# A change to a kernel

A Trainium2 kernel in raw Bass. Each change is traced through the code before it is run; then its result is given, and at the end why.

## The inputs

From the reference program:

~~~python
kernel_name = 'mk_conv_attn_hybrid_d2_conv_nhwc128_r2_56ab4b'
~~~

The reference program's inputs, by name, type and shape:

~~~text
x: float32 [2, 32, 32, 64]
L0_conv_w_qkv: float32 [64, 192]
L0_conv_b_qkv: float32 [192]
L0_conv_rpb: float32 [4, 13, 13]
L0_conv_w_proj: float32 [64, 64]
L0_conv_b_proj: float32 [64]
L1_attn_ln_weight: float32 [64]
L1_attn_ln_bias: float32 [64]
L1_ffn_ffn_w1: float32 [33, 19, 64, 256]
L1_ffn_ffn_b1: float32 [33, 19, 256]
L1_ffn_ffn_w2: float32 [33, 19, 256, 64]
L1_ffn_ffn_b2: float32 [33, 19, 64]
L1_ffn_wq: float32 [33, 19, 64, 64]
L1_ffn_wk: float32 [33, 19, 64, 64]
L1_ffn_wv: float32 [33, 19, 64, 64]
L1_ffn_wo: float32 [33, 19, 64, 64]
L1_ffn_attn_mask: bool [33, 19]
L1_ffn_ffn_mask: bool [33, 19]
~~~

## The kernel

This version passes the check below. Parts that the changes do not touch are left out, as marked.

~~~python
import concourse.bass as bass
from concourse import mybir
from concourse.alu_op_type import AluOpType as ALU
from contextlib import ExitStack
F32 = mybir.dt.float32
F32R = mybir.dt.float32r
I32 = mybir.dt.int32
U32 = mybir.dt.uint32
U8 = mybir.dt.uint8
ACT = mybir.ActivationFunctionType
AX = mybir.AxisListType
B, IMG, C = 2, 32, 64
N = IMG * IMG
NT = N // 128
NH, KW = 4, 7
HD = C // NH
RW = 2 * KW - 1
WIN = KW * IMG
OUTSIDE = 1.0e30
NB, NOPS = 33, 19
HID = 256
DEAD = 1000.0
FIRST, REST = {}, {}
# ... lines 24 to 31 left out
REC = {"w1": (0, HID), "w2": (HID, HID + 2 * C), "b1": (HID + 2 * C, HID + 2 * C + 2), "b2": (HID + 2 * C + 2, HID + 2 * C + 3)}
NREC = HID + 2 * C + 3
PAD = IMG
def laid_out(i):
# ... lines 36 to 39 left out
    def put(name, v):
        to, cols = (first, FIRST) if name in FIRST else (rest, REST)
        lo, hi = cols[name]
        to[:v.shape[0], lo:hi] = v.reshape(v.shape[0], hi - lo)
    def diagonal(w):
        w = w.reshape(C, -1, C)
        out = np.zeros((B, C, w.shape[1], B, C), np.float32)
        for b in range(B):
            out[b, :, :, b, :] = w
        return out.reshape(B * C, -1)
# ... lines 50 to 63 left out
    put("qkb", np.tile(i["L0_conv_b_qkv"][:2 * C].reshape(2, C).T, (B, 1)))
# ... lines 65 to 82 left out
def first_row(r):
    return min(max(r - KW // 2, 0), IMG - KW)
ROWS = 8
GROUPS = IMG // ROWS
LANES = ROWS * IMG
def slot(r, kr):
    return kr - r + (KW // 2 if r // ROWS < GROUPS - 1 else KW - 1)
SLOTS = max(slot(r, first_row(r) + KW - 1) for r in range(IMG)) + 1
def key_rows(g):
    for kr in range(IMG):
        qs = [q for q in range(ROWS * g, ROWS * g + ROWS) if first_row(q) <= kr < first_row(q) + KW]
        if qs:
            yield kr, qs[0], len(qs)
def build(nc, x_tok, x_chan, first, rest, rec, rpb, masks, wq, wk, wv, wo, out):
    ctx = ExitStack()
    with ctx:
        def sb(name, shape, dt=F32):
            return ctx.enter_context(nc.sbuf_tensor(name, shape, dt))
        def sem(name):
            return ctx.enter_context(nc.semaphore(name))
        sfirst = sb("sfirst", [128, FIRST["all"][1]])
        srest = sb("srest", [128, REST["all"][1]])
        def kc(name, rows=128):
            t, cols = (sfirst, FIRST) if name in FIRST else (srest, REST)
            lo, hi = cols[name]
            return t[0:rows, lo:hi]
# ... lines 109 to 138 left out
        mv = sb("mv", [128, NT * B, 2])
        sd = sb("sd", [128, 2, NT * B])
        rstd = sb("rstd", [128, NT * B])
# ... lines 142 to 149 left out
        cinv = sb("cinv", [128, B * NT])
        stage = sb("stage", [128, NREC])
        w1z = sb("w1z", [128, B, HID])
        live = sb("live", [128, NREC - HID])
        w2l = live[:, 0:2 * C].rearrange("p (k d) -> p k d", k=2)
        b1l = live[:, 2 * C:2 * C + 2]
        b2l = live[:, 2 * C + 2:2 * C + 3]
        aw = sb("aw", [128, 4, B, C])
        m8 = sb("m8", [1, 2, NB * NOPS], U8)
        mx8 = sb("mx8", [1, 8])
        ix8 = sb("ix8", [1, 8], U32)
# ... lines 161 to 170 left out
        a = gnT[:, :].rearrange("p (t b c) -> p t b c", **tokens)
        xn = kT[:, :].rearrange("p (t b c) -> p t b c", **tokens)
        flatp = prob[:, :, :].rearrange("p i w -> p (i w)")
        t2 = flatp[:, 0:N].rearrange("p (t b c) -> p t b c", **tokens)
        mf = flatp[0:1, N:N + 2 * NB * NOPS].rearrange("u (i n) -> u i n", i=2)
        xchan = flatp[:, 0:N]
        rawbias = sim1[:, 0:RW * IMG].rearrange("p (d k) -> p d k", d=RW)
        code = dinv[0:1, :, :, :, :].rearrange("u g b r w -> u (g b r w)")[:, 0:NOPS * NB]
        t1b = cen[:, :, :, :]
        y = vbd[:, NT:2 * NT, :, :]
        xc = vbd[:, 2 * NT:3 * NT, :, :].rearrange("p t b c -> p b t c")
        H = att[:, :]
# ... lines 183 to 186 left out
        PS = ctx.enter_context(nc.psum_tensor("PS", [128, 8 * 512], F32))
        def bank(i, n=1):
            return PS[:, 512 * i:512 * (i + n)]
        d_x, d_first, d_rest, d_xtok, d_rpb = sem("d_x"), sem("d_first"), sem("d_rest"), sem("d_xtok"), sem("d_rpb")
        d_mask, d_w, d_aw, d_out = sem("d_mask"), sem("d_w"), sem("d_aw"), sem("d_out")
        zeroed, held = sem("zeroed"), sem("held")
        pe_vb, pe_avg, pe_q, pe_k = sem("pe_vb"), sem("pe_avg"), sem("pe_q"), sem("pe_k")
        pe_s, pe_v, pe_rb, pe_pv, pe_pr = sem("pe_s"), sem("pe_v"), sem("pe_rb"), sem("pe_pv"), sem("pe_pr")
        pe_nT, pe_sim, pe_rB, pe_u, pe_y = sem("pe_nT"), sem("pe_sim"), sem("pe_rB"), sem("pe_u"), sem("pe_y")
        pe_hT, pe_row, pe_z, pe_h, pe_oT = sem("pe_hT"), sem("pe_row"), sem("pe_z"), sem("pe_h"), sem("pe_oT")
        pe_aqkv, pe_asc, pe_atr, pe_ao, pe_ay = sem("pe_aqkv"), sem("pe_asc"), sem("pe_atr"), sem("pe_ao"), sem("pe_ay")
        chain, dve_zero, dve_rs = sem("chain"), sem("dve_zero"), sem("dve_rs")
        dve_brow, dve_avg, dve_var, dve_gn, dve_tab, dve_qb = (sem("dve_brow"), sem("dve_avg"), sem("dve_var"),
                                                              sem("dve_gn"), sem("dve_tab"), sem("dve_qb"))
        dve_q, dve_s, dve_v, dve_t, dve_ri, dve_att, dve_t1 = (sem("dve_q"), sem("dve_s"), sem("dve_v"), sem("dve_t"),
                                                               sem("dve_ri"), sem("dve_att"), sem("dve_t1"))
        dve_ve0, dve_ve1, dve_xn, dve_xa, dve_dia, dve_r, dve_xc, dve_y, dve_h0 = (
            sem("dve_ve0"), sem("dve_ve1"), sem("dve_xn"), sem("dve_xa"), sem("dve_dia"), sem("dve_r"), sem("dve_xc"),
            sem("dve_y"), sem("dve_h0"))
        h_ready, decided, w_live, dve_z, dve_o = sem("h_ready"), sem("decided"), sem("w_live"), sem("dve_z"), sem("dve_o")
        dve_aqkv, dve_amx, dve_apn, dve_apt, dve_ao = (sem("dve_aqkv"), sem("dve_amx"), sem("dve_apn"), sem("dve_apt"),
                                                       sem("dve_ao"))
        act_sd, act_q, act_k, act_p, act_rb = sem("act_sd"), sem("act_q"), sem("act_k"), sem("act_p"), sem("act_rb")
        act_sqrt, act_xh, act_xa, act_e, act_f, act_us = (sem("act_sqrt"), sem("act_xh"), sem("act_xa"), sem("act_e"),
                                                          sem("act_f"), sem("act_us"))
        act_z, act_ap, act_root = sem("act_z"), sem("act_ap"), sem("act_root")
        pool_xb, pool_d, pool_xn, pool_t1b, pool_t2, pool_h0 = sem("pool_xb"), sem("pool_d"), sem("pool_xn"), sem("pool_t1b"), sem("pool_t2"), sem("pool_h0")
        pool_links, act_v = sem("pool_links"), sem("act_v")
        aw_v = [w.rearrange("s o c d -> (s o) c d") for w in (wq, wk, wv, wo)]
        NQ = 2
        HALF = N // NQ
        def pending(eng, reg):
            k = eng.snap(reg, min_val=0, max_val=4 * NB - 1)
            return k
        def hold(eng, s, value):
            eng.wait_ge(s, value)
            eng.sem_inc(held, 1)
        block = ctx.enter_context(nc.Block())
        @block.sync
        def _(sp):
            sp.dma_start(xchan[:, :], x_chan).then_inc(d_x, 16)
            sp.dma_start(sfirst[:, :], first).then_inc(d_first, 16)
            for h in range(NH):
                src = bass.AP(rpb.tensor, rpb.offset + h * (RW * RW + 2 * PAD) + PAD + (KW - 1) - (IMG - 1),
                              [[1, IMG], [RW, RW], [1, IMG]])
                sp.dma_start(rawbias[IMG * h:IMG * h + IMG, :, :], src).then_inc(d_rpb, 16)
            sp.dma_start(srest[:, :], rest).then_inc(d_rest, 16)
            sp.dma_start(xtok[:, :, :, :], x_tok).then_inc(d_xtok, 16)
            sp.dma_start(m8[:, :, :], masks).then_inc(d_mask, 16)
            n = sp.alloc_register("sp_n")
            nf = sp.alloc_register("sp_nf")
            na = sp.alloc_register("sp_na")
            for r in (n, nf, na):
                sp.reg_mov(r, 0)
            key = sp.alloc_register("sp_key")
            sp.wait_ge(decided, 1)
            sp.reg_load(key, ctl[0:1, 0:1])
            with sp.While(lambda: sp.snap(key) < 4 * NB):
                k = pending(sp, key)
                op = sp.value_load(ix8[0:1, 0:1], min_val=0, max_val=NOPS - 1)
                row = sp.snap((k // 4) * NOPS + op, min_val=0, max_val=NB * NOPS - 1)
                with sp.If(k % 2 == 1):
                    sp.wait_ge(pe_ay, sp.snap(na) * NQ + 1)
                    for i in range(4):
                        for b in range(B):
                            sp.dma_start(aw[C * b:C * b + C, i, b, :],
                                         aw_v[i][bass.ds(row, 1), :, :].rearrange("u c d -> (u c) d")).then_inc(d_aw, 16)
                    sp.reg_add(na, na, 1)
                with sp.If((k // 2) % 2 == 1):
                    sp.wait_ge(w_live, sp.snap(nf) + 1)
                    sp.dma_start(stage[:, :], rec[bass.ds(row, 1), :, :].rearrange("u p w -> (u p) w")).then_inc(d_w, 16)
                    sp.reg_add(nf, nf, 1)
                sp.reg_add(n, n, 1)
                hold(sp, decided, sp.snap(n) + 1)
                sp.reg_load(key, ctl[0:1, 0:1])
            for j in range(NQ):
                sp.wait_ge(dve_o, j + 1)
                sp.dma_start(out[:, 4 * j:4 * j + 4, :, :], cen[:, 4 * j:4 * j + 4, :, :]).then_inc(d_out, 16)
            sp.wait_ge(d_out, 16 * NQ)
        @block.gpsimd
        def _(pool):
            made = [0]
            def then(ins):
                made[0] += 1
                ins.then_inc(pool_links, 1)
                pool.wait_ge(pool_links, made[0])
            nc.gpsimd.memset(qbd[C:2 * C, :, 0, :, :], 0.0).then_inc(zeroed, 1)
            pool.wait_ge(zeroed, 1)
            nc.gpsimd.memset(vbd[:, :, :, :], 0.0).then_inc(zeroed, 1)
            pool.wait_ge(zeroed, 2)
            nc.gpsimd.memset(w1z[:, :, :], 0.0)
            nc.gpsimd.memset(aw[:, :, :, :], 0.0)
# ... lines 279 to 284 left out
            nc.gpsimd.tensor_tensor(xtok[:, :, :, :].rearrange("p t b c -> p (t b) c"),
                                    xtok[:, :, :, :].rearrange("p t b c -> p (t b) c"),
                                    brow[:, :].unsqueeze(1).broadcast_to([128, NT * B, C]), ALU.add).then_inc(pool_xb, 1)
            def diagonals(g):
                pool.wait_ge(dve_ri, g + 1)
                if g >= 2:
                    pool.wait_ge(pe_rb, g - 1)
                for b in range(B):
                    ins = nc.gpsimd.tensor_tensor(
                        dinv[:, g % 2, b, :, :],
                        kc("eye32").unsqueeze(1).broadcast_to([128, ROWS, IMG]),
                        prinv[:, ROWS * g:ROWS * g + ROWS, b].unsqueeze(2).broadcast_to([128, ROWS, IMG]), ALU.mult)
                ins.then_inc(pool_d, 1)
            def norm1(g):
                cols = slice(4 * g, 4 * g + 4)
                last = g == GROUPS - 1
                pool.wait_ge(dve_rs, g + 1)
                if not last:
                    then(nc.gpsimd.tensor_tensor(rs[:, 2:4, cols], rs[:, 0:2, cols],
                                                 minus_half[:, 0:1].unsqueeze(2).broadcast_to([128, 2, 4]), ALU.pow))
                else:
                    pool.wait_ge(dve_xn, 1)
                wide = [128, 4, C]
                flat = "p t b c -> p (t b) c"
                then(nc.gpsimd.tensor_tensor(cen[:, 2 * g:2 * g + 2, :, :].rearrange(flat), t1[:, 2 * g:2 * g + 2, :, :].rearrange(flat),
                                             mv[:, cols, 0].unsqueeze(2).broadcast_to(wide), ALU.subtract))
                nc.gpsimd.tensor_tensor(a[:, 2 * g:2 * g + 2, :, :].rearrange(flat), cen[:, 2 * g:2 * g + 2, :, :].rearrange(flat),
                                        rs[:, 2, cols].unsqueeze(2).broadcast_to(wide), ALU.mult)
                if not last:
                    twice = [128, 4, 2, C]
                    nc.gpsimd.tensor_tensor(xn2[:, 2 * g:2 * g + 2, :, :].rearrange("p t b (k c) -> p (t b) k c", k=2),
                                            cen[:, 2 * g:2 * g + 2, :, :].rearrange(flat).unsqueeze(2).broadcast_to(twice),
                                            rs[:, 3, cols].unsqueeze(2).unsqueeze(3).broadcast_to(twice), ALU.mult)
                pool.drain()
                pool.sem_inc(pool_xn, 1)
            diagonals(0)
            diagonals(1)
# ... lines 322 to 327 left out
            nc.gpsimd.tensor_tensor(t1b[:, :, :, :].rearrange("p t b c -> p (t b) c"), t1[:, :, :, :].rearrange("p t b c -> p (t b) c"),
                                    kc("lnb").unsqueeze(1).broadcast_to([128, NT * B, C]), ALU.add).then_inc(pool_t1b, 1)
            wide = [128, NT // 2, C]
            def half(j):
                return slice(4 * j, 4 * j + 4), slice(4 * B * j, 4 * B * j + 4 * B, B)
            def inverse_root(n, cols):
                pool.wait_ge(dve_ve0, n)
                then(nc.gpsimd.tensor_tensor(rstd[:, cols], sd[:, 0, cols], minus_half[:, 0:1].broadcast_to([128, NT // 2]), ALU.pow))
            for j in range(NQ):
                t, cols = half(j)
                inverse_root(2 * j + 1, cols)
                of = y[:, t, 0, :]
                then(nc.gpsimd.tensor_tensor(of, of, mv[:, cols, 0].unsqueeze(2).broadcast_to(wide), ALU.subtract))
                then(nc.gpsimd.tensor_tensor(of, of, rstd[:, cols].unsqueeze(2).broadcast_to(wide), ALU.mult))
                then(nc.gpsimd.tensor_tensor(of, of, kc("lnw").unsqueeze(1).broadcast_to(wide), ALU.mult))
                nc.gpsimd.tensor_tensor(t2[:, t, 0, :], of, t1b[:, t, 0, :], ALU.add).then_inc(pool_t2, 1)
                inverse_root(2 * j + 2, cols)
                pool.wait_ge(pool_t2, j + 1)
                then(nc.gpsimd.tensor_tensor(of, t2[:, t, 0, :], mv[:, cols, 0].unsqueeze(2).broadcast_to(wide), ALU.subtract))
                nc.gpsimd.tensor_tensor(xn[:, t, 0, :], of, rstd[:, cols].unsqueeze(2).broadcast_to(wide), ALU.mult).then_inc(pool_h0, 1)
        @block.tensor
        def _(pe):
            pe.sem_inc(pe_ay, 1)
            pe.wait_ge(d_first, 16)
            pe.wait_ge(dve_avg, 1)
            nc.tensor.matmul(bank(2)[:, 0:1], kc("pairavg"), gmv[:, 0:1], start=True, stop=True).then_inc(pe_avg, 1)
            pe.wait_ge(dve_avg, 2)
            nc.tensor.matmul(bank(2)[:, 1:2], kc("pairavg"), gtmp[:, 1:2], start=True, stop=True).then_inc(pe_avg, 1)
            for j in range(NQ):
                pe.wait_ge(dve_gn, j + 1)
                cols = gnT[:, HALF * j:HALF * j + HALF]
                nc.tensor.matmul(bank(4 + j), wqkv[:, 0, :], cols,
                                 start=True, stop=True).then_inc(pe_q, 1)
                nc.tensor.matmul(bank(6 + j), wqkv[:, 1, :], cols,
                                 start=True, stop=True).then_inc(pe_k, 1)
            def values(r):
                for h in range(NH):
                    ins = nc.tensor.matmul(bank(0, 2)[IMG * h:IMG * h + IMG, IMG * r:IMG * r + IMG],
                                           gnT[:, IMG * r:IMG * r + IMG],
                                           wqkv[:, 2, :].rearrange("p (b c) -> p b c", b=B)[:, :, HD * h:HD * h + HD],
                                           start=True, stop=True)
                if r % 16 == 15:
                    ins.then_inc(pe_v, 1)
            RING = (2, 3, 7)
            def scores(r):
                if r >= len(RING):
                    pe.wait_ge(dve_s, B * (r - len(RING) + 1))
                elif r == 2:
                    pe.wait_ge(act_k, 2)
                for b in range(B):
                    ins = nc.tensor.matmul(bank(RING[r % 3])[:, 256 * b:256 * b + WIN],
                                           qbd[:, r, b, :, :].rearrange("p h w -> p (h w)"),
                                           kT[:, IMG * first_row(r):IMG * first_row(r) + WIN],
                                           start=True, stop=True)
                ins.then_inc(pe_s, 1)
            def norms(g):
                pe.wait_ge(pool_d, g + 1)
                if g >= 1:
                    pe.wait_ge(dve_t1, g)
                    pe.wait_ge(act_rb, g)
                for b in range(B):
                    ins = nc.tensor.matmul(bank(6)[C * b:C * b + C, 0:LANES], kc("vmask")[:, 0:C],
                                           dinv[:, g % 2, b, :, :].rearrange("p r w -> p (r w)"), start=True, stop=True)
                ins.then_inc(pe_rb, 1)
# ... lines 392 to 405 left out
            def project(g):
                pe.wait_ge(dve_att, g + 1)
                pe.wait_ge(act_rb, g + 1)
                for t in (2 * g, 2 * g + 1):
                    ins = nc.tensor.matmul(bank(6)[:, LANES + 128 * (t % 2):LANES + 128 * (t % 2) + 128],
                                           att[:, 128 * t:128 * t + 128], wpr, start=True, stop=True)
                ins.then_inc(pe_pr, 1)
            def normal_tokens(j):
                if j == 0:
                    pe.wait_ge(pool_xn, 2)
                else:
                    pe.wait_ge(pool_xn, 3)
                    pe.wait_ge(dve_xn, 1)
                for b in range(B):
                    for t in range(4 * j, 4 * j + 4):
                        to = bank(b) if j == 0 else bank(7 - b)
                        ins = nc.tensor.transpose(to[:, 128 * (t % 4):128 * (t % 4) + 128], xn2[:, t, b, :], ident)
                    ins.then_inc(pe_nT, 1)
# ... lines 424 to 426 left out
            for r in range(IMG // 2):
                values(r)
            pe.wait_ge(zeroed, 2)
            pe.wait_ge(dve_zero, 1)
            pe.wait_ge(dve_gn, NQ)
# ... lines 432 to 474 left out
            def similarities(b, m):
                i = NT * b + m
                if m == 0:
                    pe.wait_ge(dve_xa, B + b + 1)
                    pe.wait_ge(act_xa, B + b + 1)
                if i >= 2:
                    pe.wait_ge(act_e, i - 1)
                for part, lhs in enumerate((xh, xl)):
                    for j in range(NQ):
                        ins = nc.tensor.matmul(bank(2 + 2 * (i % 2) + j), lhs[:, b, 128 * m:128 * m + 128],
                                               xa[:, b, HALF * j:HALF * j + HALF], start=part == 0, stop=part == 1)
                ins.then_inc(pe_sim, 1)
            def row_norms(b, j):
                pe.wait_ge(dve_dia, NQ * b + j + 1)
                if b == 1:
                    pe.wait_ge(act_e, B * NT)
                nc.tensor.matmul(bank(2 * b + j), kc("ones"), dia[:, 4 * j:4 * j + 4, :].rearrange("p t n -> p (t n)"),
                                 start=True, stop=True).then_inc(pe_rB, 1)
# ... lines 493 to 506 left out
            def to_tokens(b, j, to):
                pe.wait_ge(act_us, NQ * b + j + 1)
                for t in range(4 * j, 4 * j + 4):
                    ins = nc.tensor.matmul(to[:, C * t:C * t + C], us[:, b, 128 * t:128 * t + 128], kc("fold"),
                                           start=True, stop=True)
                ins.then_inc(pe_y, 1)
# ... lines 513 to 540 left out
            for j in range(NQ):
                pe.wait_ge(pool_h0, j + 1)
                pe.wait_ge(dve_h0, j + 1)
                for t in range(4 * j, 4 * j + 4):
# ... lines 545 to 547 left out
            def decide_row(count):
                pe.wait_ge(h_ready, count)
                nc.tensor.transpose(bank(1)[0:1, 0:C], H[0:C, 0:1], ident[0:C, 0:C]).then_inc(pe_row, 1)
# ... lines 551 to 557 left out
            with pe.While(lambda: pe.snap(key) < 4 * NB):
                k = pending(pe, key)
                with pe.If(k % 2 == 1):
# ... lines 561 to 570 left out
                    ins.then_inc(pe_aqkv, 1)
                    pe.wait_ge(dve_aqkv, done + 1)
                    for u in range(B * NT):
                        b, t = u // NT, u % NT
                        if u:
                            pe.wait_ge(act_ap, done * (B * NT) + u)
                        for j in range(NQ):
                            ins = nc.tensor.matmul(bank(j), aq[C * b:C * b + C, 128 * t:128 * t + 128],
                                                   ak[C * b:C * b + C, HALF * j:HALF * j + HALF], start=True, stop=True)
                        ins.then_inc(pe_asc, 1)
                        pe.wait_ge(dve_apn, done * (B * NT) + u + 1)
                        for kt in range(NT):
                            ins = nc.tensor.transpose(bank(2, 2)[:, 128 * kt:128 * kt + 128],
                                                      ap_[:, 128 * kt:128 * kt + 128], ident)
                        ins.then_inc(pe_atr, 1)
                        pe.wait_ge(dve_apt, done * (B * NT) + u + 1)
                        for kt in range(NT):
                            ins = nc.tensor.matmul(bank(4, 2)[C * b:C * b + C, 128 * t:128 * t + 128],
                                                   av[:, 128 * kt + C * b:128 * kt + C * b + C],
                                                   apt[:, 128 * kt:128 * kt + 128], start=kt == 0, stop=kt == NT - 1)
                        ins.then_inc(pe_ao, 1)
                    pe.wait_ge(dve_ao, done + 1)
                    for j in range(NQ):
                        nc.tensor.matmul(bank(6 + j), aw[:, 3, :, :].rearrange("p b c -> p (b c)"),
# ... lines 595 to 597 left out
                with pe.If((k // 2) % 2 == 0):
                    hold(pe, h_ready, pe.snap(hv))
                    decide_row(1)
                with pe.If((k // 2) % 2 == 1):
                    done = pe.snap(nf)
                    have = pe.snap(hv)
                    pe.wait_ge(w_live, done + 2)
                    for j in range(NQ):
                        pe.wait_ge(h_ready, have + (j - 1))
                        for b in range(B):
                            for mc in range(2):
                                nc.tensor.matmul(bank(4 * j + 2 * b + mc), w1z[:, b, 128 * mc:128 * mc + 128],
                                                 H[:, HALF * j:HALF * j + HALF], start=True, stop=True).then_inc(pe_z, 1)
                            if (j, b) == (1, 0):
                                hold(pe, h_ready, have + 1)
                                decide_row(1)
                        pe.wait_ge(act_z, done * 6 + 4 * j + 2)
                        if j == 0:
                            pe.wait_ge(dve_z, done * 2 + 2)
                        for kc_ in range(2):
                            for b in range(B):
                                ins = nc.tensor.matmul(bank(4 * j)[C * b:C * b + C, :], w2l[:, kc_, :], z[:, j, b, kc_, :],
                                                       start=kc_ == 0, stop=kc_ == 1)
                        ins.then_inc(pe_h, 1)
                    pe.reg_add(nf, nf, 1)
                    pe.reg_add(hv, hv, NQ)
                pe.reg_add(n, n, 1)
                hold(pe, decided, pe.snap(n) + 1)
                pe.reg_load(key, ctl[0:1, 0:1])
            have = pe.snap(hv)
            for j in range(NQ):
                pe.wait_ge(h_ready, have + (j - 1))
                for t in range(4 * j, 4 * j + 4):
                    ins = nc.tensor.transpose(bank(2 + j)[:, 128 * (t % 4):128 * (t % 4) + 128],
                                              H[:, 128 * t:128 * t + 128], ident)
                ins.then_inc(pe_oT, 1)
        @block.scalar
        def _(act):
            act.wait_ge(d_first, 16)
            def have_table(n, f):
                nc.scalar.activation(warm[:, n:n + 1], kc("pairavg")[:, 0:1], f)
            have_table(0, ACT.Sqrt)
            act.wait_ge(dve_var, 1)
            nc.scalar.activation(gtmp[:, 3:4], gtmp[:, 2:3], ACT.Sqrt).then_inc(act_sd, 1)
            act.wait_ge(dve_qb, 1)
            def queries(j, h):
                rows = slice(IMG // 2 * j, IMG // 2 * (j + 1))
                ins = nc.scalar.activation(qbd[0:C, rows, 0, h, :], bank(4 + j)[0:C, :].rearrange("p (r w) -> p r w", w=IMG),
                                           ACT.Identity, scale=kc("qmask", C)[:, h:h + 1], bias=qbm[0:C, h:h + 1])
                if h == NH - 1:
                    ins.then_inc(act_q, 1)
            def values(c, h):
                if h == 0:
                    act.wait_ge(pe_v, c + 1)
                if (c, h) == (0, 0):
                    act.wait_ge(zeroed, 2)
                part = slice(IMG * h, IMG * h + IMG)
                ins = nc.scalar.activation(vbd[part, 16 * c:16 * c + 16, :, HD * h:HD * h + HD],
                                           bank(c)[part, :].rearrange("p (r b d) -> p r b d", b=B, d=HD), ACT.Copy)
                if h == NH - 1:
                    ins.then_inc(act_v, 1)
            def divisors(g):
                act.wait_ge(pe_rb, g + 1)
                if g >= 2:
                    act.wait_ge(dve_att, g - 1)
                nc.scalar.activation(rbs[:, g % 2, :], bank(6)[:, 0:LANES], ACT.Copy).then_inc(act_rb, 1)
            def high(n):
                act.wait_ge(pe_nT, n + 1)
                j, b = n // B, n % B
                of, cols = bank(b) if j == 0 else bank(7 - b), slice(HALF * j, HALF * j + HALF)
                nc.scalar.activation(xh[:, b, cols], of, ACT.Copy).then_inc(act_xh, 1)
                act.wait_ge(act_xh, n + 1)
                nc.scalar.activation(xa[0:C, b, cols], xh[0:C, b, cols].bitcast(F32), ACT.Copy).then_inc(act_xa, 1)
            act.wait_ge(pe_q, 1)
            for h in range(NH):
# ... lines 673 to 697 left out
            act.wait_ge(dve_rs, GROUPS)
            cols = slice(NT * B - 4, NT * B)
            nc.scalar.activation(rs[:, 2:4, cols], rs[:, 0:2, cols], ACT.Sqrt).then_inc(act_root, 1)
            have_table(2, ACT.Exp)
            for b in range(B):
                high(B + b)
            def expsim(b, m):
                i = NT * b + m
                act.wait_ge(pe_sim, i + 1)
                nc.scalar.activation(sims[b][:, N * m:N * m + N], bank(2 + 2 * (i % 2), 2), ACT.Exp, scale=2.0,
                                     accum_out=rsum[:, i:i + 1]).then_inc(act_e, 1)
            def expcol(b, m):
                i = NT * b + m
                act.wait_ge(dve_r, i + 1)
                if b == 0:
                    if m >= 4:
                        act.wait_ge(pe_u, m - 3)
                    to, of = ff[:, m % 4, :], rr[:, m % 4, :]
                else:
                    to, of = big[:, N * m:N * m + N], sim1[:, N * m:N * m + N]
                nc.scalar.activation(to, of, ACT.Exp, accum_out=csum[:, i:i + 1]).then_inc(act_f, 1)
            def take_sums(b, j):
                act.wait_ge(pe_u, NT if b == 0 else NT + j + 1)
                nc.scalar.activation(us[:, b, HALF * j:HALF * j + HALF], bank(6 - 2 * b + j), ACT.Copy).then_inc(act_us, 1)
            def root(n, j):
                act.wait_ge(dve_ve1, n + 1)
                cols = slice(4 * B * j + 1, 4 * B * j + 4 * B, B)
                nc.scalar.activation(sd[:, 1, cols], sd[:, 0, cols], ACT.Sqrt).then_inc(act_sqrt, 1)
            for m in range(NT):
# ... lines 727 to 744 left out
            root(3, 1)
            n, nf, na = (act.alloc_register(f"act_{s}") for s in ("n", "nf", "na"))
            for r in (n, nf, na):
                act.reg_mov(r, 0)
            key = act.alloc_register("act_key")
            act.wait_ge(decided, 1)
            act.reg_load(key, ctl[0:1, 0:1])
            with act.While(lambda: act.snap(key) < 4 * NB):
                k = pending(act, key)
                with act.If(k % 2 == 1):
                    done = act.snap(na)
                    for u in range(B * NT):
                        act.wait_ge(dve_amx, done * (B * NT) + u + 1)
                        nc.scalar.activation(ap_, bank(0, 2), ACT.Exp, scale=C ** -0.5, bias=am_stat[:, 1:2],
                                             accum_out=am_stat[:, 2:3]).then_inc(act_ap, 1)
                    act.reg_add(na, na, 1)
                with act.If((k // 2) % 2 == 1):
                    done = act.snap(nf)
                    act.wait_ge(w_live, done + 2)
                    for j in range(NQ):
                        for b, mc in ((0, 0), (0, 1), (1, 0), (1, 1))[:2 * j + 2]:
                            act.wait_ge(pe_z, done * 8 + 4 * j + 2 * b + mc + 1)
                            nc.scalar.activation(z[:, j, b, mc, :], bank(4 * j + 2 * b + mc), ACT.Relu,
                                                 bias=b1l[:, mc:mc + 1]).then_inc(act_z, 1)
                    act.reg_add(nf, nf, 1)
                act.reg_add(n, n, 1)
                hold(act, decided, act.snap(n) + 1)
                act.reg_load(key, ctl[0:1, 0:1])
        @block.vector
        def _(dve):
            links = [0]
            def link(ins):
                links[0] += 1
                ins.then_inc(chain, 1)
                dve.wait_ge(chain, links[0])
            v = nc.vector
            dve.sem_inc(w_live, 1)
            nc.vector.memset(qbd[0:C, :, 1, :, :], 0.0).then_inc(dve_zero, 1)
            dve.wait_ge(d_x, 16)
            for j in range(NQ):
                ins = v.bn_stats(gstat[:, j, :], xchan[:, HALF * j:HALF * j + HALF])
            link(ins)
            v.bn_aggr(gmv[:, :], gstat[:, :, :].rearrange("p j s -> p (j s)")).then_inc(dve_avg, 1)
            dve.wait_ge(pe_avg, 1)
            link(v.tensor_tensor(gtmp[:, 0:1], gmv[:, 0:1], bank(2)[:, 0:1], ALU.subtract))
            link(v.tensor_tensor(gtmp[:, 1:2], gtmp[:, 0:1], gtmp[:, 0:1], ALU.mult))
            dve.wait_ge(dve_avg, 1)
            v.tensor_tensor(gtmp[:, 1:2], gtmp[:, 1:2], gmv[:, 1:2], ALU.add).then_inc(dve_avg, 1)
            dve.wait_ge(d_first, 16)
            v.tensor_scalar(qbm[:, :], kc("qmask"), qkb[:, 0:1], None, ALU.mult).then_inc(dve_qb, 1)
            dve.wait_ge(pe_avg, 2)
            v.tensor_scalar(gtmp[:, 2:3], bank(2)[:, 1:2], 1e-5, None, ALU.add).then_inc(dve_var, 1)
            dve.wait_ge(act_sd, 1)
            link(v.reciprocal(gtmp[:, 4:5], gtmp[:, 3:4]))
            for j in range(NQ):
                v.tensor_scalar(gnT[:, HALF * j:HALF * j + HALF], xchan[:, HALF * j:HALF * j + HALF], bank(2)[:, 0:1],
                                gtmp[:, 4:5], ALU.subtract, ALU.mult).then_inc(dve_gn, 1)
            dve.wait_ge(d_rpb, 16 * NH)
            backwards = bass.AP(rawbias.tensor, rawbias.offset + RW * IMG - 1, [rawbias.ap[0], [-IMG, RW], [-1, IMG]])
            dve.wait_ge(d_rest, 16)
            link(v.scalar_tensor_tensor(bias[:, :, :], backwards, -1.0,
                                        kc("outside").unsqueeze(1).broadcast_to([128, RW, IMG]), ALU.mult, ALU.add))
            def queries(j, h):
                rows = slice(IMG // 2 * j, IMG // 2 * (j + 1))
                if h == 0:
                    dve.wait_ge(pe_q, j + 1)
                ins = v.tensor_scalar(qbd[C:2 * C, rows, 1, h, :],
                                      bank(4 + j)[C:2 * C, :].rearrange("p (r w) -> p r w", w=IMG),
                                      qkb[C:2 * C, 0:1], kc("qmask")[C:2 * C, NH + h:NH + h + 1], ALU.add, ALU.mult)
                if h == NH - 1:
                    ins.then_inc(dve_q, 1)
            dve.wait_ge(zeroed, 1)
            for h in range(NH):
                queries(0, h)
            dve.wait_ge(pe_vb, 1)
            v.tensor_tensor(brow[:, :], kc("pb"), bank(3)[:, 0:C], ALU.add).then_inc(dve_brow, 1)
            def shifted_scores(i):
                r = i // B
                d = first_row(r) - r + KW - 1
                dve.wait_ge(pe_s, r + 1)
                if i >= 4:
                    dve.wait_ge(act_p, i - 3)
                v.tensor_tensor_reduce(out=sneg[:, i % 4, :],
                                       in0=bank((2, 3, 7)[r % 3])[:, 256 * (i % B):256 * (i % B) + WIN],
                                       in1=bias[:, d:d + KW, :].rearrange("p d k -> p (d k)"), scale=1.0, scalar=3.0e38,
                                       op0=ALU.add, op1=ALU.min, accum_out=nmax[:, i:i + 1]).then_inc(dve_s, 1)
# ... lines 831 to 848 left out
            def normalise(g):
                dve.wait_ge(pe_pv, g + 1)
                dve.wait_ge(act_rb, g + 1)
                v.tensor_tensor(att[:, LANES * g:LANES * g + LANES], bank(4 + g % 2)[:, 0:LANES], rbs[:, g % 2, :],
                                ALU.mult).then_inc(dve_att, 1)
            def residual(g):
                dve.wait_ge(pe_pr, g + 1)
                dve.wait_ge(pool_xb, 1)
                v.tensor_tensor(t1[:, 2 * g:2 * g + 2, :, :].rearrange("p t b c -> p (t b c)"),
                                bank(6)[:, LANES:LANES + 2 * 128],
                                xtok[:, 2 * g:2 * g + 2, :, :].rearrange("p t b c -> p (t b c)"), ALU.add).then_inc(dve_t1, 1)
            def token_stats(src, cols):
                for t, b in cols:
                    ins = v.bn_stats(bst[:, B * t + b, :], src[:, t, b, :])
                link(ins)
                for t, b in cols:
                    ins = v.bn_aggr(mv[:, B * t + b, :], bst[:, B * t + b, :])
                link(ins)
            def norm1_stats(g):
                dve.wait_ge(dve_t1, g + 1)
                token_stats(t1, [(t, b) for t in (2 * g, 2 * g + 1) for b in range(B)])
                cols = slice(4 * g, 4 * g + 4)
                link(v.tensor_scalar(rs[:, 0, cols], mv[:, cols, 1], 1e-5, None, ALU.add))
                link(v.tensor_scalar(rs[:, 1, cols], rs[:, 0, cols], 1e-24, None, ALU.mult))
                v.scalar_tensor_tensor(rs[:, 1, cols], mv[:, cols, 1], float(C), rs[:, 1, cols], ALU.mult, ALU.max)
                dve.drain()
                dve.sem_inc(dve_rs, 1)
            def low(n):
                j, b = n // B, n % B
                dve.wait_ge(act_xh, n + 1)
                src, cols = bank(b) if j == 0 else bank(7 - b), slice(HALF * j, HALF * j + HALF)
                link(v.tensor_tensor(xl[:, b, cols], src, xh[:, b, cols].bitcast(F32), ALU.subtract))
                v.tensor_copy(xa[C:2 * C, b, cols], xl[C:2 * C, b, cols].bitcast(F32)).then_inc(dve_xa, 1)
# ... lines 882 to 916 left out
            dve.wait_ge(d_mask, 16)
            dve.wait_ge(zeroed, 3)
            link(v.tensor_copy(mf[:, :, :], m8[:, :, :]))
            link(v.scalar_tensor_tensor(mf[0:1, 0, :], mf[0:1, 1, :], 2.0, mf[0:1, 0, :], ALU.mult, ALU.add))
            link(v.tensor_scalar(mf[0:1, 1, :], mf[0:1, 0, :], 0.0, DEAD, ALU.is_equal, ALU.mult))
            link(v.tensor_tensor(mf[0:1, 0, :], mf[0:1, 0, :], mf[0:1, 1, :], ALU.add))
            link(v.tensor_tensor(code[:, :].rearrange("u (o s) -> u s o", s=NB), mf[0:1, 0, :].rearrange("u (s o) -> u s o", o=NOPS),
                                 kc("step4", 1).unsqueeze(2).broadcast_to([1, NB, NOPS]), ALU.add))
            def inverse_sums(b, j):
                dve.wait_ge(act_e, NT * b + 4 * j + 4)
                if b:
                    dve.wait_ge(pe_rB, NQ * b)
                at = slice(NT * b + 4 * j, NT * b + 4 * j + 4)
                link(v.reciprocal(rinv[:, at], rsum[:, at]))
                v.tensor_tensor(dia[:, 4 * j:4 * j + 4, :], ident.unsqueeze(1).broadcast_to([128, 4, 128]),
                                rinv[:, at].unsqueeze(2).broadcast_to([128, 4, 128]), ALU.mult).then_inc(dve_dia, 1)
            def rows(b, m):
                if b == 0 and m >= 4:
                    dve.wait_ge(pe_u, m - 3)
                of = sims[b][:, N * m:N * m + N]
                v.tensor_tensor(rr[:, m % 4, :] if b == 0 else of, of, bank(2 * b, 2), ALU.mult).then_inc(dve_r, 1)
            def columns(b, m):
                i = NT * b + m
                dve.wait_ge(act_f, i + 1)
                link(v.reciprocal(cinv[:, i:i + 1], csum[:, i:i + 1]))
                v.tensor_scalar(xc[:, b, m, :], a[:, m, b, :], cinv[:, i:i + 1], None, ALU.mult).then_inc(dve_xc, 1)
            for j in range(NQ):
                inverse_sums(0, j)
# ... lines 945 to 953 left out
            columns(0, NT - 1)
            def keep(b, tiles, of):
                n = len(tiles)
                t = slice(tiles[0], tiles[0] + n)
                link(v.scalar_tensor_tensor(y[:, t, b, :], of[:, C * t.start:C * t.stop].rearrange("p (t c) -> p t c", c=C), -0.1,
                                            a[:, t, b, :], ALU.mult, ALU.add))
            def variances(src, b, tiles, eps, signal):
                token_stats(src, [(t, b) for t in tiles])
                cols = slice(B * tiles[0] + b, B * tiles[-1] + b + 1, B)
                v.tensor_scalar(sd[:, 0, cols], mv[:, cols, 1], eps, None, ALU.add).then_inc(signal, 1)
            def half(j):
                return range(4 * j, 4 * j + 4)
            dve.wait_ge(pe_rB, 2 * NQ)
            for m in range(NT):
                rows(1, m)
                if m:
                    columns(1, m - 1)
                if m == 5:
                    dve.wait_ge(pe_y, NQ)
                    keep(0, half(0), bank(0))
                    variances(y, 0, half(0), 1e-6, dve_ve0)
            columns(1, NT - 1)
            dve.wait_ge(pool_t2, 1)
            variances(t2, 0, half(0), 1e-5, dve_ve0)
            keep(0, half(1), bank(0))
            variances(y, 0, half(1), 1e-6, dve_ve0)
            def normed(j, of, n):
                tiles = half(j)
                cols = slice(4 * B * j + 1, 4 * B * j + 4 * B, B)
                dve.wait_ge(pe_y, NQ + j + 1)
                keep(1, tiles, of)
                variances(y, 1, tiles, 1e-6, dve_ve1)
                dve.wait_ge(act_sqrt, n)
                link(v.reciprocal(rstd[:, cols], sd[:, 1, cols]))
                for t in tiles:
                    ins = v.scalar_tensor_tensor(y[:, t, 1, :], y[:, t, 1, :], mv[:, B * t + 1, 0:1], kc("lnw"), ALU.subtract, ALU.mult)
                link(ins)
                for t in tiles:
                    ins = v.scalar_tensor_tensor(t2[:, t, 1, :], y[:, t, 1, :], rstd[:, B * t + 1:B * t + 2], t1b[:, t, 1, :],
                                                 ALU.mult, ALU.add)
                link(ins)
                variances(t2, 1, tiles, 1e-5, dve_ve1)
                dve.wait_ge(act_sqrt, n + 1)
                link(v.reciprocal(rstd[:, cols], sd[:, 1, cols]))
                for t in tiles:
                    ins = v.tensor_scalar(xn[:, t, 1, :], t2[:, t, 1, :], mv[:, B * t + 1, 0:1], rstd[:, B * t + 1:B * t + 2],
                                          ALU.subtract, ALU.mult)
                ins.then_inc(dve_h0, 1)
            def decide(row):
                dve.drain()
                v.max(mx8[:, :], row)
                v.tensor_scalar(kcand[0:1, 0, :], kc("step4", 1), keyf[0:1, 0:1], DEAD, ALU.is_le, ALU.mult)
                dve.drain()
                v.max_index(ix8[:, :], mx8[:, :], row)
                dve.drain()
                op = dve.value_load(ix8[0:1, 0:1], min_val=0, max_val=NOPS - 1)
                v.tensor_tensor(kcand[0:1, 1, :], kcand[0:1, 0, :], code[0:1, bass.ds(op * NB, NB)], ALU.add)
                dve.drain()
                v.tensor_reduce(keyf[:, :], kcand[0:1, 1, :], AX.X, ALU.min)
                dve.drain()
                v.tensor_copy(ctl[:, :], keyf[:, :]).then_inc(decided, 1)
                dve.drain()
            dve.wait_ge(pool_t1b, 1)
            dve.wait_ge(pool_h0, 1)
            decide(xn[0:1, 0, 0, 0:NOPS])
            normed(0, bank(1), 1)
            dve.wait_ge(pool_t2, 2)
            variances(t2, 0, half(1), 1e-5, dve_ve0)
            dve.wait_ge(pe_hT, 1)
            v.tensor_copy(H[:, 0:HALF], bank(7)).then_inc(h_ready, 1)
            normed(1, bank(6), 3)
            dve.wait_ge(pe_hT, 2)
            v.tensor_copy(H[:, HALF:2 * HALF], bank(6)).then_inc(h_ready, 1)
            n, nf, na = (dve.alloc_register(f"dve_{s}") for s in ("n", "nf", "na"))
            for r in (n, nf, na):
                dve.reg_mov(r, 0)
            key = dve.alloc_register("dve_key")
            dve.reg_load(key, ctl[0:1, 0:1])
            with dve.While(lambda: dve.snap(key) < 4 * NB):
                k = pending(dve, key)
                with dve.If(k % 2 == 1):
                    done = dve.snap(na)
                    dve.wait_ge(pe_aqkv, done + 1)
                    v.tensor_copy(aq, bank(0, 2))
                    v.tensor_copy(ak, bank(2, 2))
                    v.tensor_copy(av, bank(4, 2)).then_inc(dve_aqkv, 1)
                    for u in range(B * NT):
                        dve.wait_ge(pe_asc, done * (B * NT) + u + 1)
                        v.tensor_reduce(am_stat[:, 0:1], bank(0, 2), AX.X, ALU.max, negate=True)
                        dve.drain()
                        v.tensor_scalar(am_stat[:, 1:2], am_stat[:, 0:1], C ** -0.5, None, ALU.mult).then_inc(dve_amx, 1)
                        dve.wait_ge(act_ap, done * (B * NT) + u + 1)
                        v.reciprocal(am_stat[:, 3:4], am_stat[:, 2:3])
                        dve.drain()
                        v.tensor_scalar(ap_, ap_, am_stat[:, 3:4], None, ALU.mult).then_inc(dve_apn, 1)
                        dve.wait_ge(pe_atr, done * (B * NT) + u + 1)
                        v.tensor_copy(apt, bank(2, 2)).then_inc(dve_apt, 1)
                    dve.wait_ge(pe_ao, done * (B * NT) + B * NT)
                    v.tensor_copy(ao, bank(4, 2)).then_inc(dve_ao, 1)
                    for j in range(NQ):
                        dve.wait_ge(pe_ay, done * NQ + j + 2)
                        v.tensor_copy(H[:, HALF * j:HALF * j + HALF], bank(6 + j)).then_inc(h_ready, 1)
                    dve.reg_add(na, na, 1)
                with dve.If((k // 2) % 2 == 0):
                    hold(dve, pe_row, dve.snap(n) + 1)
                    decide(bank(1)[0:1, 0:NOPS])
                with dve.If((k // 2) % 2 == 1):
                    done = dve.snap(nf)
                    hold(dve, d_w, done * 16 + 16)
                    dve.drain()
                    for b in range(B):
                        v.tensor_copy(w1z[C * b:C * b + C, b, :], stage[C * b:C * b + C, 0:HID])
                    v.tensor_copy(live[:, :], stage[:, HID:]).then_inc(w_live, 1)
                    dve.drain()
                    for j in range(NQ):
                        if j == 0:
                            for mc in range(2):
                                dve.wait_ge(pe_z, done * 8 + 2 + mc + 1)
                                v.tensor_scalar(z[:, 0, 1, mc, :], bank(2 + mc), b1l[:, mc:mc + 1], 0.0,
                                                ALU.add, ALU.max).then_inc(dve_z, 1)
                        else:
                            hold(dve, pe_row, dve.snap(n) + 1)
                            decide(bank(1)[0:1, 0:NOPS])
                        dve.wait_ge(pe_h, done * NQ + j + 1)
                        v.tensor_scalar(H[:, HALF * j:HALF * j + HALF], bank(4 * j), b2l[:, 0:1], None,
                                        ALU.add).then_inc(h_ready, 1)
                    dve.reg_add(nf, nf, 1)
                dve.reg_add(n, n, 1)
                dve.reg_load(key, ctl[0:1, 0:1])
            for j in range(NQ):
                dve.wait_ge(pe_oT, j + 1)
                v.tensor_tensor(cen[:, 4 * j:4 * j + 4, :, :].rearrange("p t b c -> p (t b c)"), bank(2 + j),
                                t2[:, 4 * j:4 * j + 4, :, :].rearrange("p t b c -> p (t b c)"), ALU.add).then_inc(dve_o, 1)
def kernel(**inputs):
    import numpy as _np
    import concourse.bacc as _bacc
    from concourse import mybir as _mybir
    from concourse.bass_utils import run_bass_kernel_spmd as _run
    nc = _bacc.Bacc("TRN2", target_bir_lowering=False, num_devices=1)
    arrays, args = {}, []
    for name, v in laid_out({k: _np.asarray(v) for k, v in inputs.items()}).items():
        v = _np.ascontiguousarray(v)
        arrays[f"in_{name}_dram"] = v
        args.append(nc.dram_tensor(f"in_{name}_dram", v.shape, _mybir.dt.from_np(v.dtype), kind="ExternalInput").ap())
    args.append(nc.dram_tensor("out_dram", (128, NT, B, C), F32, kind="ExternalOutput").ap())
# ... lines 1099 to 1102 left out
~~~

## The check

Each version is built for the chip and then run in the instruction-level simulator with its race detector on. The run must end, and the outputs must be finite and agree with the reference within bounds. A version can fail by a data race, a semaphore race, a deadlock, NaN or inf, wrong values, a read of memory that it has not written, or a refusal by the build. The simulator fills memory that was never written with NaN and refuses most reads of bytes that still belong to an earlier tile.

## Change 1, to the kernel above

~~~diff
--- before.py
+++ after.py
@@ -209,6 +209,7 @@
         act_sd, act_q, act_k, act_p, act_rb = sem("act_sd"), sem("act_q"), sem("act_k"), sem("act_p"), sem("act_rb")
         act_sqrt, act_xh, act_xa, act_e, act_f, act_us = (sem("act_sqrt"), sem("act_xh"), sem("act_xa"), sem("act_e"),
                                                           sem("act_f"), sem("act_us"))
+        ffn_done = sem("ffn_done")
         act_z, act_ap, act_root = sem("act_z"), sem("act_ap"), sem("act_root")
         pool_xb, pool_d, pool_xn, pool_t1b, pool_t2, pool_h0 = sem("pool_xb"), sem("pool_d"), sem("pool_xn"), sem("pool_t1b"), sem("pool_t2"), sem("pool_h0")
         pool_links, act_v = sem("pool_links"), sem("act_v")
@@ -633,6 +634,8 @@
                 ins.then_inc(pe_oT, 1)
         @block.scalar
         def _(act):
+            act.sem_inc(w_live, 1)
+            act.wait_ge(zeroed, 3)
             act.wait_ge(d_first, 16)
             def have_table(n, f):
                 nc.scalar.activation(warm[:, n:n + 1], kc("pairavg")[:, 0:1], f)
@@ -760,7 +763,12 @@
                     act.reg_add(na, na, 1)
                 with act.If((k // 2) % 2 == 1):
                     done = act.snap(nf)
-                    act.wait_ge(w_live, done + 2)
+                    hold(act, d_w, done * 16 + 16)
+                    hold(act, ffn_done, done + 1)
+                    for b in range(B):
+                        nc.scalar.activation(w1z[C * b:C * b + C, b, :], stage[C * b:C * b + C, 0:HID], ACT.Copy)
+                    nc.scalar.activation(live[:, :], stage[:, HID:], ACT.Copy).then_inc(w_live, 1)
+                    act.drain()
                     for j in range(NQ):
                         for b, mc in ((0, 0), (0, 1), (1, 0), (1, 1))[:2 * j + 2]:
                             act.wait_ge(pe_z, done * 8 + 4 * j + 2 * b + mc + 1)
@@ -778,7 +786,7 @@
                 ins.then_inc(chain, 1)
                 dve.wait_ge(chain, links[0])
             v = nc.vector
-            dve.sem_inc(w_live, 1)
+            dve.sem_inc(ffn_done, 1)
             nc.vector.memset(qbd[0:C, :, 1, :, :], 0.0).then_inc(dve_zero, 1)
             dve.wait_ge(d_x, 16)
             for j in range(NQ):
@@ -983,21 +991,20 @@
                 dve.wait_ge(pe_y, NQ + j + 1)
                 keep(1, tiles, of)
                 variances(y, 1, tiles, 1e-6, dve_ve1)
+                for t in tiles:
+                    ins = v.scalar_tensor_tensor(y[:, t, 1, :], y[:, t, 1, :], mv[:, B * t + 1, 0:1], kc("lnw"), ALU.subtract, ALU.mult)
                 dve.wait_ge(act_sqrt, n)
                 link(v.reciprocal(rstd[:, cols], sd[:, 1, cols]))
-                for t in tiles:
-                    ins = v.scalar_tensor_tensor(y[:, t, 1, :], y[:, t, 1, :], mv[:, B * t + 1, 0:1], kc("lnw"), ALU.subtract, ALU.mult)
-                link(ins)
                 for t in tiles:
                     ins = v.scalar_tensor_tensor(t2[:, t, 1, :], y[:, t, 1, :], rstd[:, B * t + 1:B * t + 2], t1b[:, t, 1, :],
                                                  ALU.mult, ALU.add)
                 link(ins)
                 variances(t2, 1, tiles, 1e-5, dve_ve1)
+                at = slice(4 * j, 4 * j + 4)
+                v.tensor_tensor(y[:, at, 1, :], t2[:, at, 1, :], mv[:, cols, 0].unsqueeze(2).broadcast_to([128, 4, C]), ALU.subtract)
                 dve.wait_ge(act_sqrt, n + 1)
                 link(v.reciprocal(rstd[:, cols], sd[:, 1, cols]))
-                for t in tiles:
-                    ins = v.tensor_scalar(xn[:, t, 1, :], t2[:, t, 1, :], mv[:, B * t + 1, 0:1], rstd[:, B * t + 1:B * t + 2],
-                                          ALU.subtract, ALU.mult)
+                ins = v.tensor_tensor(xn[:, at, 1, :], y[:, at, 1, :], rstd[:, cols].unsqueeze(2).broadcast_to([128, 4, C]), ALU.mult)
                 ins.then_inc(dve_h0, 1)
             def decide(row):
                 dve.drain()
@@ -1014,13 +1021,13 @@
                 v.tensor_copy(ctl[:, :], keyf[:, :]).then_inc(decided, 1)
                 dve.drain()
             dve.wait_ge(pool_t1b, 1)
-            dve.wait_ge(pool_h0, 1)
-            decide(xn[0:1, 0, 0, 0:NOPS])
             normed(0, bank(1), 1)
             dve.wait_ge(pool_t2, 2)
             variances(t2, 0, half(1), 1e-5, dve_ve0)
             dve.wait_ge(pe_hT, 1)
             v.tensor_copy(H[:, 0:HALF], bank(7)).then_inc(h_ready, 1)
+            dve.wait_ge(pool_h0, 1)
+            decide(xn[0:1, 0, 0, 0:NOPS])
             normed(1, bank(6), 3)
             dve.wait_ge(pe_hT, 2)
             v.tensor_copy(H[:, HALF:2 * HALF], bank(6)).then_inc(h_ready, 1)
@@ -1059,12 +1066,7 @@
                     decide(bank(1)[0:1, 0:NOPS])
                 with dve.If((k // 2) % 2 == 1):
                     done = dve.snap(nf)
-                    hold(dve, d_w, done * 16 + 16)
-                    dve.drain()
-                    for b in range(B):
-                        v.tensor_copy(w1z[C * b:C * b + C, b, :], stage[C * b:C * b + C, 0:HID])
-                    v.tensor_copy(live[:, :], stage[:, HID:]).then_inc(w_live, 1)
-                    dve.drain()
+                    hold(dve, w_live, done + 2)
                     for j in range(NQ):
                         if j == 0:
                             for mc in range(2):
@@ -1077,6 +1079,8 @@
                         dve.wait_ge(pe_h, done * NQ + j + 1)
                         v.tensor_scalar(H[:, HALF * j:HALF * j + HALF], bank(4 * j), b2l[:, 0:1], None,
                                         ALU.add).then_inc(h_ready, 1)
+                    dve.drain()
+                    dve.sem_inc(ffn_done, 1)
                     dve.reg_add(nf, nf, 1)
                 dve.reg_add(n, n, 1)
                 dve.reg_load(key, ctl[0:1, 0:1])
~~~

### Trace

1. The hunks in order.
   - A new semaphore, `ffn_done`.
   - ACT starts with `act.sem_inc(w_live, 1)` and a wait `zeroed >= 3`.
   - ACT's FFN branch takes over `d_w`, waits on `ffn_done`, and copies `stage` into `w1z` and `live`.
   - DVE's initial increment goes to `ffn_done`.
   - `normed` moves the `y` update above the `act_sqrt` wait. It also splits the `xn` formula into two `tensor_tensor` instructions through `y`.
   - The first `decide` moves after the first H copy.
   - DVE's FFN branch loses the copies and two drains, and waits on `w_live`.
   - DVE drains and increments `ffn_done` at the end of the FFN.

2. Values of `w_live`. The only increments are ACT's start (1) and each `live` copy (2, 3, ...). SP waits for `nf + 1`, while PE and DVE wait for `done + 2`. On the first FFN, SP passes at 1, DMAs `stage`, and `d_w` becomes 16. ACT passes 16 and `ffn_done >= 1`, copies, and `w_live` becomes 2. PE and DVE then pass. On the second, SP needs 2, so `stage` has been read before it is overwritten, and `d_w` reaches 32. Can `w_live` reach 3 before SP passes at 2? No, because ACT needs that SP DMA first. The same cycle holds for FFN number m.

3. Values of `ffn_done`. DVE gives 1 at the start, then 2 after the first FFN. ACT waits for `done + 1`: 1, 2, and so on. DVE can give `done + 2` only after `w_live >= done + 2`, which ACT gives after its own wait. No increment overtakes a wait, and neither engine waits on the other's future step.

4. Overwriting `w1z` and `live`. The readers are PE (`w1z`, `w2l`), DVE (`b1l`, `b2l`) and ACT (`b1l`). DVE's last H write follows `pe_h >= done*2 + 2`. That covers PE's final `w2l` matmul, and PE waited for `act_z >= done*6 + 6`, so ACT's six bias reads are done. DVE's own `b2l` read is ended by `dve.drain()` before `dve.sem_inc(ffn_done, 1)`. Every reader is therefore ordered before the next copies.

5. Reading them after the copies. Only the last of ACT's three copies increments. The Trainium skill's PSUM page calls the ScalarE queue strict FIFO and says an increment attached to an engine instruction fires on its completion. ACT's own `b1l` pointer read comes after `act.drain()`, and also after `pe_z`, which itself follows `w_live`. DVE's `b1l` read follows `hold(dve, w_live, done + 2)`. The copies are SBUF fp32, `[64, 256]` at partitions 0 and 64 and `[128, 131]` for `live`, with equal shapes. ACT's Copy is legal there.

6. Zeros in `w1z`. Pool's memset fills the off-diagonal halves. ACT now waits `zeroed >= 3` before everything, so its copies and `w_live` carry that order to PE. Could the wait at ACT's start deadlock? The third increment lies in the left-out lines 279 to 284, between the memsets and the xtok addition. If it came after a wait for `dve_brow` it would close a cycle through `act_sd`. The printed lines show no such placement, and the memsets themselves wait only on `zeroed`. This remains an unseen point. The later `zeroed >= 2` on ACT is merely already satisfied.

7. What did PE gain from DVE's old `w_live` signal? At 2 it implied that DVE had finished its prologue. Now it does not. FFN j=0 writes banks 0 to 3. DVE's prologue reads of banks 0 and 1 (`keep`, `normed(0, bank(1), 1)`) now precede the first `decide`, and PE cannot reach FFN work without the weights SP loads after `decided >= 1`. j=1 writes banks 4 to 7. PE waits `h_ready >= have`, where `have` comes from left-out initial lines; h_ready 1 and 2 follow the reads of banks 7 and 6. The last transposes into bank 6 are earlier on PE itself and required `dve_h0 >= 2`. In later iterations bank 0 is covered by `h_ready >= have - 1`, bank 4 by `h_ready >= have`, and bank 1 by `decided`; `ffn_done` feeds `w_live` as well. After an attention pass, banks 0 to 5 are covered by `dve_apn`, `dve_apt` and `dve_ao`.

8. ACT's `z` writes formerly followed DVE's old signal. They now follow `pe_z`, which PE issues after its prologue transposes (needing `dve_h0` 2) and after `w_live`. Old readers of `z` are covered by step 4.

9. `ctl` and `ix8` against the next `decide`. In an FFN pass DVE decides at j=1, after `pe_h`, which needs `act_z` of this pass, so ACT has loaded its key. It also follows `w_live`, hence `d_w`, hence SP's load of `ix8`. PE sends `pe_row` inside the same pass. No register read is overtaken.

10. `normed`, first half. `token_stats` links both `bn_stats` and `bn_aggr`, so `y` and `mv` are stable before the in-place update. The four updates are followed by `link(v.reciprocal(rstd...))`. Waiting on that later instruction of the FIFO covers the earlier ones, so `y` and `rstd` are both complete when `t2` is formed. The VectorE page's stale same-engine read needs no intervening wait; here one exists.

11. `normed`, second half. For j=0, `cols = slice(1, 8, 2)` gives 1, 3, 5, 7; for j=1 it gives 9, 11, 13, 15. Each has four columns, matching `at` 0:4 or 4:8, with broadcast shape `[128, 4, 64]`. `t2` is linked before the variances, `mv` is linked inside them, and the reads of old `y` ended at `link(ins)`. New `y = t2 - mean` is complete after the linked reciprocal, then `xn = y * rstd`. The algebra is unchanged. Pool touches only b=0 slices and even columns. All operands are SBUF and start at partition 0.

12. The moved `decide`. It reads `xn[0:1, 0, 0, 0:NOPS]`, written by Pool before `pool_h0` 1, which is still awaited. Printed writes since then go to b=1 or j=1. Could dropping the earlier wait expose `variances(t2, 0, half(1))`? `pool_t2 >= 2` follows Pool's reads of those `mv` and `sd` columns. If `pool_h0` already reads 2, both increments come from Pool in order. ACT finishes `root(3,1)` before needing `decided`, and `pe_hT` 1 precedes the loop, so no cycle forms.

13. Forecast: no printed fault. The riskiest new access is ACT overwriting `w1z` and `live` beside PE and DVE. `hold(act, ffn_done, done + 1)`, fed by the drained DVE increment, closes it. Residual risk lies in the unseen `zeroed` placement and the initial `hv`.

Verdict before the run: it passes the check (chance of passing: 87 in 100).

### Result

The version passed the check.

## Why change 1 passed

A near version failed with a data race:

~~~text
RaceCondition: Single-core race (core 0)
WRITE(live) without proper synchronization with prior op READ(live) which is DVE instruction #418, but this WRITE is only synchronized with DVE instructions through #417.
Prior Instruction I-2927 : DVE TensorScalarPtr wait:S[pe_h]>=R[DVE_tmp_2924] out=[dt.float32@att_set+512:[[1024, 128], [1, 512]]] in=[dt.float32@PS_set+2048:[[4096, 128], [1, 512]], dt.float32@live_set+130:[[131, 128], [1, 1]]] op0=AluOpType.add reverse0=False op1=AluOpType.bypass reverse1=False apply_transpose=False is_tensor_scalar_addr=False is_scalar_tensor_tensor=False is_tensor_tensor_scan=False negate_second_output=False  update:S[h_ready]++1
[cut]
~~~

From that version to this one:

~~~diff
--- before.py
+++ after.py
@@ -210,4 +210,5 @@
         act_sqrt, act_xh, act_xa, act_e, act_f, act_us = (sem("act_sqrt"), sem("act_xh"), sem("act_xa"), sem("act_e"),
                                                           sem("act_f"), sem("act_us"))
+        ffn_done = sem("ffn_done")
         act_z, act_ap, act_root = sem("act_z"), sem("act_ap"), sem("act_root")
         pool_xb, pool_d, pool_xn, pool_t1b, pool_t2, pool_h0 = sem("pool_xb"), sem("pool_d"), sem("pool_xn"), sem("pool_t1b"), sem("pool_t2"), sem("pool_h0")
@@ -348,5 +349,4 @@
         @block.tensor
         def _(pe):
-            pe.sem_inc(pe_h, 1)
             pe.sem_inc(pe_ay, 1)
             pe.wait_ge(d_first, 16)
@@ -765,5 +765,5 @@
                     done = act.snap(nf)
                     hold(act, d_w, done * 16 + 16)
-                    hold(act, pe_h, done * NQ + 1)
+                    hold(act, ffn_done, done + 1)
                     for b in range(B):
                         nc.scalar.activation(w1z[C * b:C * b + C, b, :], stage[C * b:C * b + C, 0:HID], ACT.Copy)
@@ -787,4 +787,5 @@
                 dve.wait_ge(chain, links[0])
             v = nc.vector
+            dve.sem_inc(ffn_done, 1)
             nc.vector.memset(qbd[0:C, :, 1, :, :], 0.0).then_inc(dve_zero, 1)
             dve.wait_ge(d_x, 16)
@@ -1076,7 +1077,9 @@
                             hold(dve, pe_row, dve.snap(n) + 1)
                             decide(bank(1)[0:1, 0:NOPS])
-                        dve.wait_ge(pe_h, done * NQ + j + 2)
+                        dve.wait_ge(pe_h, done * NQ + j + 1)
                         v.tensor_scalar(H[:, HALF * j:HALF * j + HALF], bank(4 * j), b2l[:, 0:1], None,
                                         ALU.add).then_inc(h_ready, 1)
+                    dve.drain()
+                    dve.sem_inc(ffn_done, 1)
                     dve.reg_add(nf, nf, 1)
                 dve.reg_add(n, n, 1)
~~~

The change moves the overwrite of `w1z` and `live` from DVE to ACT, while DVE still reads `b2l`, a view of `live`, in its last instruction of the pass. The first kernel had DVE do both, with `dve.drain()` before the copies. Now the two engines need a semaphore. `hold(act, ffn_done, done + 1)` supplies it: `ffn_done` is 1 at the start, and DVE raises it to 2 only after the j = 1 H write, `dve.drain()` and `dve.sem_inc(ffn_done, 1)`.

The near version used `hold(act, pe_h, done * NQ + 1)` with `pe_h` starting at 1. On the second FFN pass that waits for 3, which PE gives when its own j = 1 matmuls end. The same increment releases DVE's read of `b2l`, so it cannot show that this read is over. The message names exactly this read: `live_set+130`, `update:S[h_ready]++1`. `decided` does not help, since `decide` runs before that H write, which fits "only synchronized with DVE instructions through #417".

The rule comes from the message and the code: the overwrite must wait on a signal given after the last reader finishes, not on the signal that lets that reader start.

On a chip. No chip run of this version is shown, and a pass in the simulator leaves that open.

The trace in hindsight. The forecast was right. Step 4 decided it: it ends DVE's `b2l` read by the drain before `ffn_done`, the place where the near version raced. Step 6 has one false phrase, "ACT now waits `zeroed >= 3` before everything": `act.sem_inc(w_live, 1)` stands before it; the copies still follow the wait, so the conclusion holds. The numbers recounted in steps 4, 5 and 11 agree: `act_z` 6, `live` width 387 - 256 = 131, columns 1, 3, 5, 7 and 9, 11, 13, 15. Steps 6 and 7 rested partly on left-out lines, the third `zeroed` increment and the initial `hv`; the pass settles both doubts for the checker, with no deadlock and no race found.

To carry over. When a buffer's overwrite moves to another engine, list every reader, pointer scalars included, and check that the writer waits on a signal raised after the last one completes. A semaphore that merely releases that reader does not order the overwrite after it.
